# A change to a kernel

A Trainium2 kernel in raw Bass. Each change is traced through the code before it is run; then its result is given, and at the end why.

## The inputs

From the reference program:

~~~python
kernel_name = 'mk_seq_postln_d1_jaxref_r8_093476'
_drawn_inputs = setup_inputs
def setup_inputs(seed: int=0):
    np.random.seed(seed)
    _w = jnp.asarray
    def _L0_attn_setup():
        import jax, jax.numpy as jnp
        import numpy as np
        HIDDEN = 256
        HEADS = 16
        HEAD_DIM = HIDDEN // HEADS
        NEG = -10000000000.0
        key = jax.random.key(seed)
        k1, k2, k3 = jax.random.split(key, 3)
        x = jax.random.normal(k1, (2, 256, HIDDEN), dtype=jnp.float32)
        w_qkv = jax.random.normal(k2, (HIDDEN, 3 * HIDDEN), dtype=jnp.float32) / np.sqrt(HIDDEN)
        w_out = jax.random.normal(k3, (HIDDEN, HIDDEN), dtype=jnp.float32) / np.sqrt(HIDDEN)
        return {'x': x, 'w_qkv': w_qkv, 'w_out': w_out}
    _L0_attn_in = _L0_attn_setup()
    def _L0_ffn_setup():
        import jax, jax.numpy as jnp
        import numpy as np
        NUM_EXPERTS = 32
        TOP_K = 4
        HIDDEN = 256
        INTER = 96
        key = jax.random.key(seed)
        k1, k2, k3, k4 = jax.random.split(key, 4)
        hidden_states = jax.random.normal(k1, (4, 64, HIDDEN), dtype=jnp.float32)
        gate = jax.random.normal(k2, (HIDDEN, NUM_EXPERTS), dtype=jnp.float32) * 0.02
        gate_up_proj = jax.random.normal(k3, (NUM_EXPERTS, HIDDEN, 2 * INTER), dtype=jnp.float32) * 0.02
        down_proj = jax.random.normal(k4, (NUM_EXPERTS, INTER, HIDDEN), dtype=jnp.float32) * 0.02
        return {'hidden_states': hidden_states, 'gate': gate, 'gate_up_proj': gate_up_proj, 'down_proj': down_proj}
    _L0_ffn_in = _L0_ffn_setup()
    _d = {'L0_attn_x': _L0_attn_in['x'], 'L0_attn_w_qkv': _L0_attn_in['w_qkv'], 'L0_attn_w_out': _L0_attn_in['w_out'], 'L0_ffn_gate': _L0_ffn_in['gate'], 'L0_ffn_gate_up_proj': _L0_ffn_in['gate_up_proj'], 'L0_ffn_down_proj': _L0_ffn_in['down_proj']}
    _x0 = _d['L0_attn_x']
    _d['L0_attn_x'] = jax.random.normal(jax.random.fold_in(jax.random.key(seed), 1), (4, 512, 256), dtype=_x0.dtype)
    del _x0
    return _d
def setup_inputs(seed=0):
    import zlib
    import numpy as np
    out = dict(_drawn_inputs(seed))
    spreads = {}
    factors = {'L0_ffn_gate': 8.0, 'L0_ffn_gate_up_proj': 8.0, 'L0_ffn_down_proj': 8.0}
    for name, (base, spread) in spreads.items():
        noise = np.random.default_rng([zlib.crc32(name.encode()), seed]).standard_normal(out[name].shape)
        drawn = base * np.exp(spread * noise) if base else spread * noise
        out[name] = jnp.asarray(drawn.astype(out[name].dtype))
    for name, factor in factors.items():
        out[name] = (out[name] * factor).astype(out[name].dtype)
    return out
~~~

## The kernel

This version passes the check below. Parts that the changes do not touch are left out, as marked.

~~~python
from contextlib import ExitStack
import concourse.bass as bass
from concourse import mybir
ALU = mybir.AluOpType
ACT = mybir.ActivationFunctionType
AX = mybir.AxisListType
F32 = mybir.dt.float32
BF16 = mybir.dt.bfloat16
I32 = mybir.dt.int32
B, S, D = 4, 512, 256
H, HD = 16, 16
NE, FF = 32, 96
NT = B * S // 128
EPS = 1e-5
RG = 3
LAG = 4
NPT = 4
TOPK = 4
HALF = 64
CAP = B * S + HALF
ROW = D + 4
NXG = 22
WROW = 4 * FF + D
# ... lines 24 to 26 left out
NY = 22
PADDING = 1 << 20
LN_EXP_SET = 6
PAIRS = 8 * B
# ... lines 31 to 46 stand in the diff
    agenda = []
    def put(slot, *units):
        agenda.extend((slot, u) for u in units)
        agenda.sort(key=lambda entry: entry[0])
    def follow(slot, u):
# ... lines 52 to 64 left out
        elif u[0] == "proj":
            drain = u[1] == B - 2
            put(slot + 1, ("dev", u[1]))
            for n, step in enumerate(("fix", "find", "mark")):
                put(slot + (2 if drain else 2 + 2 * n), (step, u[1]))
            put(slot + (3 if drain else 9), ("ln", u[1]))
            put(slot + (8 if drain else 10), ("place", u[1]))
            put(slot + (9 if drain else 12), ("slots", u[1]))
# ... lines 73 to 78 stand in the diff
                put(slot + 7, ("etable",))
        elif u[0] == "find":
            assert all(r[1] >= u[1] - 1 or r[3] for r in rows), "weights of rows that are still to come"
    def run_slot(slot, most):
        due = [entry for entry in agenda if entry[0] <= slot]
# ... lines 84 to 118 left out
    for lo, n, slot in WEIGHTS:
# ... lines 120 to 154 left out
class Steps:
    def __init__(self):
        self.n = 0
    def one(self):
        self.n += 1
        return 1
def build(nc, x, w_qkv, w_out, gate, gup, dwn, out):
    ctx = ExitStack()
    with ctx:
        def sb(name, shape, dt):
            return ctx.enter_context(nc.sbuf_tensor(name, shape, dt))
        def sem(name):
            return ctx.enter_context(nc.semaphore(name))
# ... lines 168 to 171 left out
        def at(name, shape, dt):
            n = 2 if dt == BF16 else 4
            for d in shape[1:]:
                n *= d
            t = nc.alloc_sbuf_tensor_at(name, shape, dt, offset=place[0])
            place[0] += (n + 63) // 64 * 64
            assert place[0] <= base + region, (name, place[0] - base)
            return t
        X = sb("X", [128, NT, D], F32)
# ... lines 181 to 184 left out
        MV = sb("MV", [128, NT, 2], F32)
        RS = sb("RS", [128, NT], F32)
        RZ = sb("RZ", [128, NT], F32)
        VE = sb("VE", [128, NT], F32)
        idf = sb("idf", [128, 128], F32)
# ... lines 190 to 193 left out
        WOT = sb("WOT", [128, 2, D], F32)
        XP = sb("XP", [128, 4, TOPK, ROW], F32)
# ... lines 196 to 199 left out
        OH = sb("OH", [128, 16, NE], F32)
        MB = sb("MB", [128, NT, NE], BF16)
# ... lines 202 to 209 left out
        jcol = sb("jcol", [128, 1], F32)
        jnext = sb("jnext", [128, 1], F32)
        within = sb("within", [128, 2], F32)
        ones = sb("ones", [128, 128], BF16)
        low = sb("low", [128, 128], BF16)
        ui = sb("ui", [NE, 3 * NE], BF16)
        onef = sb("onef", [128, 128], F32)
        pad = sb("pad", [128, ROW], F32)
        NC = sb("NC", [NE, 1], F32)
        NI = sb("NI", [NE, 2], I32)
        NB = sb("NB", [NE, 128], BF16)
        EB = sb("EB", [NE, 128], BF16)
        EU = sb("EU", [NE, 3], F32)
        UB = sb("UB", [NE, 128], BF16)
        SN = sb("SN", [NE, 1], F32)
# ... lines 225 to 234 stand in the diff
        place[0] = base + 6 * WROW * 4
        XT = at("XT", [128, 2, 2, S], F32)
        WQ = at("WQ", [128, 2, 3 * D], F32)
        PA = at("PA", [128, 2, 3, 512], BF16)
        RE = at("RE", [128, 2, 512], F32)
# ... lines 240 to 256 left out
        XG = at("XG", [128, NXG, ROW], F32)
        XGT = at("XGT", [128, 2, 2, 2, 128], F32)
        SG = at("SG", [128, 2, FF], F32)
        HH = at("HH", [128, 4, FF], F32)
        HT = at("HT", [FF, 2, 2, 128], F32)
        Y = at("Y", [128, NY, D], F32)
# ... lines 263 to 272 stand in the diff
        YK = nc.dram_tensor("scratch_y", [B * S * TOPK, D], F32)
        xr = x.rearrange("b (t p) d -> p (b t) d", p=128)
        outr = out.rearrange("b (t p) d -> p (b t) d", p=128)
        w3 = W[:, :].rearrange("p (x n) -> p x n", x=NE)
        ykr = YK[:, :].rearrange("(t p k) d -> p t k d", p=128, k=TOPK)
# ... lines 278 to 280 left out
        bank = {}
# ... lines 282 to 300 left out
        misc_free = [sem(f"misc_free{k}") for k in range(2)]
# ... lines 302 to 304 left out
        max_full, max_free = sem("max_full"), sem("max_free")
        nm_in = [sem(f"nm_in{r}") for r in range(2)]
        st_full, st_exp, st_mask = sem("st_full"), sem("st_exp"), sem("st_mask")
        pv_full, raw_out, sum_recip = sem("pv_full"), sem("raw_out"), sem("sum_recip")
        ln_var, ln_rs, ln_bias, ln_out = sem("ln_var"), sem("ln_rs"), sem("ln_bias"), sem("ln_out")
        top_diff, top_exp, top_mask = sem("top_diff"), sem("top_exp"), sem("top_mask")
        row_of = sem("row_of")
# ... lines 312 to 318 stand in the diff
        gu_full, sg_out, hh_out = sem("gu_full"), sem("sg_out"), sem("hh_out")
        ht_full, ht_out = sem("ht_full"), sem("ht_out")
        y_full, y_out = sem("y_full"), sem("y_out")
        wg_out, wd_out, diag_out = sem("wg_out"), sem("wd_out"), sem("diag_out")
        yk_out = [sem(f"yk_out{r}") for r in range(NY)]
        yl_in = [sem(f"yl_in{a}") for a in range(NT // 2)]
        late_sum, early_sum, x_sum = sem("late_sum"), sem("early_sum"), sem("x_sum")
        out_done = sem("out_done")
        def full(u):
            k, n = bank[u]
            return misc_full[k], n + 1
        def free(u):
            k, n = bank[u]
            return misc_free[k], n + 1
        def wait_misc(e, u):
            k, n = bank[u]
            if n:
                e.wait_ge(misc_free[k], n)
        def wait_const(e, *names):
            e.wait_ge(consts, max(READY[n] for n in names))
# ... lines 339 to 347 left out
        def wait_all_rows(e):
            for q in range(4):
                e.wait_ge(xs_out[q], 64 * B)
        def pair_scores(u, h0, whole, both, two):
            if u < 2:
                return [(h0 + u, whole, 0)]
# ... lines 354 to 366 stand in the diff
                skip_runtime_bounds_check_because="counts of rows and experts bound what the tables hold")[1]
        block = ctx.enter_context(nc.Block())
        @block.sync
        def _(e):
            slot = {}
# ... lines 372 to 385 stand in the diff
                    e.dma_start(X[:, 0:4, :], xr[:, 0:4, :]).then_inc(x_in[0], 16)
                    e.dma_start(WQ[:, :, :], w_qkv.rearrange("(c p) n -> p c n", p=128)).then_inc(wq_in, 16)
                    wait_const(e, "ones")
                    for n in range(2):
                        for r in range(RG):
                            e.dma_start(KS[r][96 + n:97 + n, :, :].rearrange("p h (q c) -> p (h q) c", c=128),
                                        ones[0:32, :]).then_inc(one_in, 16)
# ... lines 393 to 422 left out
                elif kind == "w":
# ... lines 424 to 439 left out
                    e.dma_start(w3[0:FF, lo:lo + n, 4 * FF:WROW],
                                dwn[lo:lo + n].rearrange("x p n -> p x n")).then_inc(w_in, 16)
                elif kind == "nmout":
                    s, = a
                    g, h0 = s // 2, 4 * (s % 2)
                    e.wait_ge(*free(("sendmax", s)))
                    wait_st_group(e, g - RG)
                    for n in range(2):
# ... lines 448 to 454 stand in the diff
                    for j in range(EARLY):
                        load_tile(j)
                elif kind == "lead":
                    n, = a
# ... lines 459 to 478 stand in the diff
            def keep_busy(n):
                for _ in range(n):
                    e.matmul(PS[:, 0, :], idb[:, :], idb[:, :].unsqueeze(1).broadcast_to([128, 4, 128]), start=True,
                             stop=True)
            idle = {("norm", B - 1, 3): 3, ("att", B - 1, 1): 4, ("proj", B - 1, 0): 3, ("place", B - 1): 20,
                    ("ends",): 11, ("table",): 7}
            for u in plan:
# ... lines 486 to 489 left out
                if kind in MISC:
                    k = 6 + bank[u][0]
                    done = misc_full[bank[u][0]]
# ... lines 493 to 660 left out
                elif kind == "ecount":
                    wait_misc(e, u)
                    e.wait_ge(top_mask, B - 1)
                    for tt in range(NT - 4):
                        t = e.matmul(PS[0:NE, k, 0:1], MB[:, tt, :], ones[:, 0:1], start=(tt == 0),
                                     stop=(tt == NT - 5))
                    t.then_inc(done, 1)
                elif kind == "eends":
# ... lines 669 to 677 stand in the diff
                    e.transpose(PS[0:2, k, 0:128], TF[:, 4:6], idf[:, :]).then_inc(done, 1)
                elif kind == "table":
                    wait_misc(e, u)
                    e.wait_ge(tile_at, 2)
                    e.transpose(PS[0:2, k, 0:128], TF[:, 4:6], idf[:, :])
                    e.wait_ge(twice_at, 1)
                    e.matmul(PS[:, k, 128:256], ones[:, :], SD, start=True, stop=True).then_inc(done, 1)
            reg = {}
            def transpose_rows(r):
                if r:
# ... lines 688 to 701 stand in the diff
                if r >= 2:
# ... lines 703 to 718 stand in the diff
            def transpose_hidden(r):
                if r:
                    e.wait_ge(ht_out, r)
                for j in (2 * r, 2 * r + 1):
                    e.wait_ge(hh_out, j + 1)
                    t = e.transpose(PS[0:FF, 1, 128 * (j % 2):128 * (j % 2) + 128], HH[:, j % 4, :], idf[:, :])
                t.then_inc(ht_full, 1)
            def down(r):
                if r >= 2:
# ... lines 728 to 743 stand in the diff
            e.wait_ge(w_in, 48 * kinds["w"])
            load_experts(0)
            transpose_rows(0)
            for r in range(ROUNDS + 1):
# ... lines 748 to 751 left out
                if r < ROUNDS:
                    gate_and_up(r)
# ... lines 754 to 767 stand in the diff
        def _(e):
            step = Steps()
# ... lines 770 to 773 left out
            def inverse_deviation(n, t, tiles):
                y = RS[:, t:t + tiles]
                e.wait_ge(ln_var, n)
                e.activation(y, VE[:, t:t + tiles], ACT.Ln).then_inc(act_step, step.one())
                e.wait_ge(act_step, step.n)
                e.activation(y, y, ACT.Exp, scale=-0.5).then_inc(ln_rs, 1)
            def scale_rows(n, t, tiles):
                e.wait_ge(ln_bias, n)
                for q in range(tiles):
                    e.activation(X[:, t + q, :], X[:, t + q, :], ACT.Identity, bias=RZ[:, t + q:t + q + 1],
                                 scale=RS[:, t + q:t + q + 1]).then_inc(ln_out, 1)
# ... lines 785 to 872 left out
            def results_out(r):
                e.wait_ge(y_full, r + 1)
                for j in (2 * r, 2 * r + 1):
                    if j >= NY:
                        e.wait_ge(yk_out[j % NY], 16 * (j // NY))
                at = 2 * r % NY
                e.activation(Y[:, at:at + 2, :].rearrange("p n d -> p (n d)"), PS[:, 2 + r % 2, :],
# ... lines 880 to 891 stand in the diff
            for r in range(ROUNDS + 1):
                if r:
                    hidden_out(r - 1)
                if r < ROUNDS:
                    silu(2 * r)
# ... lines 897 to 911 stand in the diff
            def variance(t, signal, value):
                e.wait_ge(signal, value)
                for q in range(2):
                    e.bn_stats(ST[:, t + q, :], X[:, t + q, :]).then_inc(dve_step, step.one())
                e.wait_ge(dve_step, step.n)
                for q in range(2):
                    e.bn_aggr(MV[:, t + q, :], ST[:, t + q, :]).then_inc(dve_step, step.one())
                e.wait_ge(dve_step, step.n)
                e.tensor_scalar(VE[:, t:t + 2], MV[:, t:t + 2, 1], EPS, None, ALU.add).then_inc(ln_var, 1)
            def refine(n, t, tiles):
                ve, y, z = VE[:, t:t + tiles], RS[:, t:t + tiles], RZ[:, t:t + tiles]
                e.wait_ge(ln_rs, n)
                e.scalar_tensor_tensor(out=z, in0=y, scalar=-0.5, in1=ve, op0=ALU.mult,
                                       op1=ALU.mult).then_inc(dve_step, step.one())
                e.wait_ge(dve_step, step.n)
                e.tensor_tensor(z, z, y, ALU.mult).then_inc(dve_step, step.one())
                e.wait_ge(dve_step, step.n)
                e.scalar_tensor_tensor(out=y, in0=z, scalar=1.5, in1=y, op0=ALU.add,
                                       op1=ALU.mult).then_inc(dve_step, step.one())
# ... lines 931 to 936 stand in the diff
            base_step = step.n
            for u in plan:
                kind, a = u[0], u[1:]
                if kind in MISC:
                    k = 6 + bank[u][0]
                    done = misc_free[bank[u][0]]
# ... lines 943 to 949 left out
                elif kind == "resid":
# ... lines 951 to 953 left out
                    k, done = 6 + bank["qk", b, m][0], misc_free[bank["qk", b, m][0]]
# ... lines 955 to 1115 left out
                elif kind == "ends":
# ... lines 1117 to 1122 left out
                    for n, (ends, sum_of) in enumerate(((0, onef[:, 0:NE]), (0, tiles), (0, early), (2, early))):
                        e.scalar_tensor_tensor(out=OH[:, n, :], in0=EN[:, NE * ends:NE * ends + NE],
                                               scalar=jcol[:, 0:1], in1=sum_of, op0=ALU.is_le, op1=ALU.mult,
                                               accum_out=TF[:, n:n + 1]).then_inc(dve_step, step.one())
                    e.scalar_tensor_tensor(out=OH[:, 4, :], in0=EN[:, 0:NE], scalar=jnext[:, 0:1], in1=short,
                                           op0=ALU.is_equal, op1=ALU.mult,
                                           accum_out=TF[:, 8:9]).then_inc(dve_step, step.one())
# ... lines 1130 to 1137 left out
                    e.scalar_tensor_tensor(out=TF[:, 6:7], in0=TF[:, 6:7], scalar=TF[:, 3:4], in1=TF[:, 7:8],
                                           op0=ALU.add, op1=ALU.mult).then_inc(dve_step, step.one())
                    e.tensor_tensor(TF[:, 9:10], TF[:, 9:10], TF[:, 7:8], ALU.add).then_inc(dve_step, step.one())
                    e.wait_ge(dve_step, step.n)
                    e.tensor_tensor(TF[:, 4:5], TF[:, 6:7], TF[:, 9:10], ALU.add).then_inc(dve_step, step.one())
# ... lines 1143 to 1169 stand in the diff
                    e.wait_ge(*free(u))
                    wait_const(e, "onef")
                    for n, sum_of in enumerate((onef[:, 0:NE], EN[:, NE:2 * NE])):
                        e.scalar_tensor_tensor(out=OH[:, n, :], in0=EN[:, 0:NE], scalar=jcol[:, 0:1], in1=sum_of,
# ... lines 1174 to 1197 stand in the diff
                                        ALU.mult).then_inc(twice_at, 1)
            def rows_out(r):
                e.wait_ge(xgt_full, r + 1)
# ... lines 1201 to 1204 left out
            def index_rows(r):
                if 2 * r == EARLY:
                    e.wait_ge(twice_at, 3)
                at, first = 2 * r % NXG, 2 * r - EARLY
                rows = XG[:, at:at + 2, D + 1:D + 2].bitcast(I32)
                e.tensor_tensor(rows, rows, TW[:, first:first + 2].unsqueeze(2), ALU.max).then_inc(index_out, 1)
            def multiply(j):
# ... lines 1212 to 1214 left out
                    e.wait_ge(ht_full, r - 1)
                e.scalar_tensor_tensor(out=HH[:, j % 4, :], in0=PS[:, 4 + j % 4, FF:2 * FF],
                                       scalar=XG[:, j % NXG, D:D + 1], in1=SG[:, j % 2, :], op0=ALU.mult,
# ... lines 1218 to 1259 stand in the diff
            e.memset(idf[:, :], 1.0).then_inc(consts, 1)
            wait_const_before("idf1")
            e.affine_select(out=idf[:, :], in_=idf[:, :], compare_op=ALU.is_equal, fill=0.0, base=0,
# ... lines 1263 to 1293 left out
            for u in plan:
# ... lines 1295 to 1307 left out
                elif kind == "rows":
                    b, q, n = a
                    tt = 4 * b + q
                    if n == 0:
# ... lines 1312 to 1319 left out
                        e.wait_ge(xp_weight, tt + 1)
                        e.wait_ge(row_of, b + 1)
                    e.indirect_dma_start(
                        out=XS[:, :], out_offset=bass.IndirectOffsetOnAxis(
                            ap=RI[:, b % 2, TOPK * q + n:TOPK * q + n + 1], axis=0),
                        in_=XP[:, q, n, :], in_offset=None).then_inc(xs_out[q], 16)
# ... lines 1326 to 1342 stand in the diff
    import concourse.bacc as _bacc
    from concourse import mybir as _mybir
    from concourse.bass_utils import run_bass_kernel_spmd as _run
# ... lines 1346 to 1355 left out
~~~

## The check

Each version is built for the chip and then run in the instruction-level simulator with its race detector on. The run must end, and the outputs must be finite and agree with the reference within bounds. A version can fail by a data race, a semaphore race, a deadlock, NaN or inf, wrong values, a read of memory that it has not written, or a refusal by the build. The simulator fills memory that was never written with NaN and refuses most reads of bytes that still belong to an earlier tile.

## Change 1, to the kernel above

~~~diff
--- before.py
+++ after.py
@@ -31,16 +31,19 @@
 SPLITS = ((0, 3, 0), (48, 2, 1), (80, 1, 2))
 QUADS = PAIRS // 2
 PV_TILES = [(0,), (1,), (3, 2)]
-EARLY = -(-((B - 1) * S * TOPK - 127 * NE) // 128) // 2 * 2
-TILES = EARLY + (B * S * TOPK // HALF + NE - 2 * EARLY) // 2
+LATE = -(-((B - 2) * S * TOPK - (HALF - 1) * NE) // HALF) // 4 * 2
+EARLY = (-(-((B - 1) * S * TOPK - (HALF - 1) * NE) // HALF) - 2 * LATE) // 4 * 2
+TILES = (B * S * TOPK // HALF + NE) // 4 * 2
+MIDDLE = TILES - EARLY - LATE
 TOGETHER = 8
 ROUNDS = TILES // 2
+ORDER = [*range(NT // 4, NT // 2), *range(NT // 4)]
 LEADS = 2
 CONSTS = ("ones", "idf1", "idf", "mneg0", "mneg", "idb", "low", "ui1", "ui2", "ui", "iot", "jcol", "jnext", "within", "ds", "onef",
           "pad0", "pad", "xp0", "v1")
 READY = {name: n + 1 for n, name in enumerate(CONSTS)}
 MISC = ("xt", "qk", "v", "xg", "wot", "wog", "sendmax", "norm", "att", "proj", "place", "count", "ends", "table",
-        "ecount", "eends", "etable")
+        "ecount", "eends", "etable", "lcount", "lends", "ltable")
 def make_plan():
     plan = [("inputs",), ("x", 1)]
     rows, placed = [], set()
@@ -73,6 +76,10 @@
             put(slot + (9 if drain else 12), ("lnexp", u[1]))
         elif u[0] == "slots":
             placed.add(u[1])
+            if u[1] == B - 3:
+                put(slot + 1, ("lcount",))
+                put(slot + 4, ("lends",))
+                put(slot + 7, ("ltable",))
             if u[1] == B - 2:
                 put(slot + 1, ("ecount",))
                 put(slot + 4, ("eends",))
@@ -225,10 +232,11 @@
         SB = sb("SB", [NE, 128], BF16)
         EN = OH[:, 8:13, :].rearrange("p q n -> p (q n)")
         TF = sb("TF", [128, 10], F32)
-        TI = WOT[0:2, 0, 0:2 * (TILES - EARLY)].bitcast(I32)
-        TW = WOT[:, 1, 128:128 + TILES - EARLY]
+        TI = WOT[0:2, 0, 0:2 * MIDDLE].bitcast(I32)
+        TW = WOT[:, 1, 128:128 + MIDDLE]
         SD = WOT[:, 1, 192:256].bitcast(BF16)
-        ETI = WOT[0:2, 1, 0:EARLY].bitcast(I32)
+        ETI = WOT[0:2, 1, 0:2 * EARLY].bitcast(I32)
+        LTI = WOT[0:2, 1, 2 * EARLY:2 * EARLY + 2 * LATE].bitcast(I32)
         DM = sb("DM", [1, 1], F32)
         W = at("W", [128, NE * WROW], F32)
         w_end = place[0]
@@ -263,10 +271,15 @@
         WG = at("WG", [128, 4, 4 * FF], F32)
         WD = at("WD", [128, 4, D], F32)
         assert place[0] <= at_at, "the buffers of the experts end before those of the last chain"
+        YE = at("YE", [128, 2, 2, TOPK, D], F32)
         place[0] = base
-        YL = at("YL", [128, NT // 2, 2, TOPK, D], F32)
+        YL = at("YL", [128, NT // 4, 2, TOPK, D], F32)
         DG = at("DG", [128, NT, 128], F32)
         assert place[0] <= w_end, "the diagonals end with the weights"
+        xp = XP[:, :, :, :].rearrange("p q k w -> p (q k w)")[:, 0:2 * 2 * TOPK * D]
+        xp = xp.rearrange("p (n q k d) -> p n q k d", n=2, q=2, k=TOPK)
+        RESULTS = [YL[:, n, :, :, :] for n in range(NT // 4)] + [YE[:, n, :, :, :] for n in range(2)]
+        RESULTS += [xp[:, n, :, :, :] for n in range(2)]
         PS = ctx.enter_context(nc.psum_tensor("PS", [128, 8, 512], F32))
         SC = nc.dram_tensor("scratch_qk", [2, B, 2, 3, HD, 8, S], BF16)
         XS = nc.dram_tensor("scratch_slots", [NE * CAP + 128, ROW], F32)
@@ -312,7 +325,7 @@
         xp_row, xp_drain, xp_weight, xp_index = (sem(n) for n in ("xp_row", "xp_drain", "xp_weight", "xp_index"))
         xs_out = [sem(f"xs_out{q}") for q in range(4)]
         lead_in = sem("lead_in")
-        tile_at, early_at, twice_at = sem("tile_at"), sem("early_at"), sem("twice_at")
+        tile_at, early_at, late_at, twice_at = sem("tile_at"), sem("early_at"), sem("late_at"), sem("twice_at")
         dve_step, act_step, pool_step = sem("dve_step"), sem("act_step"), sem("pool_step")
         xg_in = [sem(f"xg_in{r}") for r in range(NXG)]
         xgt_full, xgt_out, index_out = sem("xgt_full"), sem("xgt_out"), sem("index_out")
@@ -354,13 +367,24 @@
             if u < 4:
                 return [(h0 + u - 2, both, 0), (h0 + u - 2, 3 - whole, 384)]
             return [(h0, two, 0), (h0 + 1, two, 256)]
-        row_starts = {lo: range(lo, min(lo + TOGETHER, end)) for first, end in ((0, EARLY), (EARLY, TILES))
+        kinds_of_tiles = ((ETI, 0, EARLY), (TI, EARLY, EARLY + MIDDLE), (LTI, EARLY + MIDDLE, TILES))
+        row_starts = {lo: range(lo, min(lo + TOGETHER, end)) for _, first, end in kinds_of_tiles
                       for lo in range(first, end, TOGETHER)}
         def table_piece(row, half, tiles):
-            table, at = (ETI, 0) if tiles[0] < EARLY else (TI, half * (TILES - EARLY) - EARLY)
-            return table[row:row + 1, at + tiles[0]:at + tiles[-1] + 1]
-        def rows_landed(j):
-            return sum(16 if t < EARLY else 32 for t in range(j % NXG, j + 1, NXG))
+            for table, first, end in kinds_of_tiles:
+                if first <= tiles[0] < end:
+                    at = half * (end - first) - first
+                    return table[row:row + 1, at + tiles[0]:at + tiles[-1] + 1]
+        def wait_table(e, j):
+            if j == 0:
+                e.wait_ge(*free(("etable",)))
+            elif j == EARLY:
+                e.wait_ge(tile_at, 3)
+            elif j == EARLY + MIDDLE:
+                e.wait_ge(*free(("ltable",)))
+        def wait_results(e, end):
+            for r in range(NY):
+                e.wait_ge(yk_out[r], 16 * len(range(r, end, NY)))
         def row_values(engine, row, most=NE * CAP):
             return nc.values_load_multi_w_load_instructions(
                 row, engines=[engine], min_val=0, max_val=most,
@@ -372,14 +396,13 @@
             def load_tile(j):
                 if j >= NXG:
                     e.wait_ge(yk_out[(j - NXG) % NY], 16 * ((j - NXG) // NY + 1))
-                halves = 1 if j < EARLY else 2
-                rows = 128 // halves
-                for n in range(halves):
+                wait_table(e, j)
+                for n in range(2):
                     if j in row_starts:
                         slot.update(zip([(t, n) for t in row_starts[j]],
                                         row_values(mybir.EngineType.SP, table_piece(0, n, row_starts[j]))))
-                    e.dma_start(XG[rows * n:rows * n + rows, j % NXG, :],
-                                XS[bass.ds(slot[j, n], rows), :]).then_inc(xg_in[j % NXG], 16)
+                    e.dma_start(XG[HALF * n:HALF * n + HALF, j % NXG, :],
+                                XS[bass.ds(slot[j, n], HALF), :]).then_inc(xg_in[j % NXG], 16)
             for u in plan:
                 kind, a = u[0], u[1:]
                 if kind == "inputs":
@@ -448,7 +471,6 @@
                         e.dma_start(QS[g % RG][96 + n:97 + n, h0:h0 + 4, :].rearrange("p h (q c) -> p (h q) c", c=128),
                                     NM[:, s % 2, n, :]).then_inc(nm_in[s % 2], 16)
                 elif kind == "early":
-                    e.wait_ge(*free(("etable",)))
                     for q in range(4):
                         wait_rows(e, B - 1, q)
                     wait_pv(e, PAIRS - 1)
@@ -459,20 +481,21 @@
                     wait_const(e, "pad")
                     e.dma_start(XS[n * CAP:(n + LEADS) * CAP, :].rearrange("(x c) w -> c x w", x=LEADS)[0:HALF],
                                 pad[0:HALF, :].unsqueeze(1).broadcast_to([HALF, LEADS, ROW])).then_inc(lead_in, 16)
-            e.wait_ge(tile_at, 3)
             e.wait_ge(spare_in, 16)
             e.wait_ge(lead_in, 16 * NE // LEADS)
             wait_all_rows(e)
             for j in range(EARLY, TILES):
                 load_tile(j)
-            for r in range(NY):
-                e.wait_ge(yk_out[r], 16 * len(range(r, TILES, NY)))
-            for t in range(0, NT, 2):
+            for i, n in enumerate(ORDER):
+                if i == 0:
+                    wait_results(e, EARLY + MIDDLE)
+                elif n == 0:
+                    wait_results(e, TILES)
                 for q in range(2):
-                    e.dma_start(YL[:, t // 2, q, :, :], ykr[:, t + q, :, :]).then_inc(yl_in[t // 2], 16)
-            for t in range(0, NT, 2):
-                e.wait_ge(ln_out, t + 2)
-                e.dma_start(outr[:, t:t + 2, :], X[:, t:t + 2, :]).then_inc(out_done, 16)
+                    e.dma_start(RESULTS[n][:, q, :, :], ykr[:, 2 * n + q, :, :]).then_inc(yl_in[n], 16)
+            for i, n in enumerate(ORDER):
+                e.wait_ge(ln_out, 2 * i + 2)
+                e.dma_start(outr[:, 2 * n:2 * n + 2, :], X[:, 2 * n:2 * n + 2, :]).then_inc(out_done, 16)
             e.wait_ge(out_done, 16 * NT // 2)
         @block.tensor
         def _(e):
@@ -669,9 +692,28 @@
                     wait_misc(e, u)
                     wait_const(e, "ui")
                     e.wait_ge(early_at, 1)
+                    e.matmul(PS[:, k, 0:3 * NE], EB[:, :], ui[:, :], start=True, stop=True)
+                    e.matmul(PS[:, k, 3 * NE:4 * NE], UB[:, :], ui[:, NE:2 * NE], start=True, stop=True)
+                    e.matmul(PS[0:NE, k, 4 * NE:4 * NE + 1], ui[:, 0:NE], EB[:, 0:1], start=True,
+                             stop=True).then_inc(done, 1)
+                elif kind == "lcount":
+                    wait_misc(e, u)
+                    e.wait_ge(top_mask, B - 2)
+                    for tt in range(NT - 8):
+                        t = e.matmul(PS[0:NE, k, 0:1], MB[:, tt, :], ones[:, 0:1], start=(tt == 0),
+                                     stop=(tt == NT - 9))
+                    t.then_inc(done, 1)
+                elif kind == "lends":
+                    wait_misc(e, u)
+                    wait_const(e, "ui")
+                    e.wait_ge(late_at, 1)
                     e.matmul(PS[:, k, 0:2 * NE], EB[:, :], ui[:, 0:2 * NE], start=True, stop=True)
-                    e.matmul(PS[0:NE, k, 2 * NE:2 * NE + 1], ui[:, 0:NE], EB[:, 0:1], start=True,
+                    e.matmul(PS[0:NE, k, 4 * NE:4 * NE + 1], ui[:, 0:NE], EB[:, 0:1], start=True,
                              stop=True).then_inc(done, 1)
+                elif kind == "ltable":
+                    wait_misc(e, u)
+                    e.wait_ge(late_at, 2)
+                    e.transpose(PS[0:2, k, 0:128], TF[:, 4:6], idf[:, :]).then_inc(done, 1)
                 elif kind == "etable":
                     wait_misc(e, u)
                     e.wait_ge(early_at, 2)
@@ -688,14 +730,13 @@
                     e.wait_ge(xgt_out, r)
                 for n in range(2):
                     j = 2 * r + n
-                    e.wait_ge(xg_in[j % NXG], rows_landed(j))
+                    e.wait_ge(xg_in[j % NXG], 32 * (j // NXG + 1))
                     for c in range(2):
                         at = D * n + 128 * c
                         t = e.transpose(PS[:, 0, at:at + 128], XG[:, j % NXG, 128 * c:128 * c + 128], idf[:, :])
                 t.then_inc(xgt_full, 1)
             def load_experts(j):
-                if j == EARLY:
-                    e.wait_ge(tile_at, 3)
+                wait_table(e, j)
                 reg.update(zip(row_starts[j], row_values(mybir.EngineType.PE, table_piece(1, 0, row_starts[j]),
                                                          (NE - 1) * WROW)))
             def gate_and_up(r):
@@ -703,16 +744,12 @@
                     e.wait_ge(hh_out, 2 * r - 2)
                 e.wait_ge(xgt_out, r + 1)
                 for j in (2 * r, 2 * r + 1):
-                    cols = 128 if j < EARLY else HALF
-                    if j >= EARLY:
-                        e.wait_ge(wg_out, j - EARLY + 1)
+                    e.wait_ge(wg_out, j + 1)
                     for c in range(2):
-                        t = e.matmul(PS[0:cols, 4 + j % 4, 0:2 * FF], XGT[:, r % 2, j % 2, c, 0:cols],
-                                     W[:, bass.ds(reg[j] + 2 * FF * c, 2 * FF)], start=(c == 0), stop=(c == 1))
-                        if j >= EARLY:
-                            t = e.matmul(PS[HALF:128, 4 + j % 4, 0:2 * FF], XGT[:, r % 2, j % 2, c, HALF:128],
-                                         WG[:, j % 4, 2 * FF * c:2 * FF * c + 2 * FF], start=(c == 0),
-                                         stop=(c == 1))
+                        e.matmul(PS[0:HALF, 4 + j % 4, 0:2 * FF], XGT[:, r % 2, j % 2, c, 0:HALF],
+                                 W[:, bass.ds(reg[j] + 2 * FF * c, 2 * FF)], start=(c == 0), stop=(c == 1))
+                        t = e.matmul(PS[HALF:128, 4 + j % 4, 0:2 * FF], XGT[:, r % 2, j % 2, c, HALF:128],
+                                     WG[:, j % 4, 2 * FF * c:2 * FF * c + 2 * FF], start=(c == 0), stop=(c == 1))
                     t.then_inc(gu_full, 1)
                 if 2 * r + 2 in row_starts:
                     load_experts(2 * r + 2)
@@ -728,16 +765,13 @@
                     e.wait_ge(y_out, r - 1)
                 e.wait_ge(ht_out, r + 1)
                 for j in (2 * r, 2 * r + 1):
-                    cols = 128 if j < EARLY else HALF
                     at = D * (j % 2)
-                    t = e.matmul(PS[0:cols, 2 + r % 2, at:at + D], HT[:, r % 2, j % 2, 0:cols],
-                                 W[0:FF, bass.ds(reg[j] + 4 * FF, D)], start=True, stop=True)
-                    if j >= EARLY:
-                        e.wait_ge(wd_out, j - EARLY + 1)
-                        t = e.matmul(PS[HALF:128, 2 + r % 2, at:at + D], HT[:, r % 2, j % 2, HALF:128],
-                                     WD[0:FF, j % 4, :], start=True, stop=True)
+                    e.matmul(PS[0:HALF, 2 + r % 2, at:at + D], HT[:, r % 2, j % 2, 0:HALF],
+                             W[0:FF, bass.ds(reg[j] + 4 * FF, D)], start=True, stop=True)
+                    e.wait_ge(wd_out, j + 1)
+                    t = e.matmul(PS[HALF:128, 2 + r % 2, at:at + D], HT[:, r % 2, j % 2, HALF:128],
+                                 WD[0:FF, j % 4, :], start=True, stop=True)
                 t.then_inc(y_full, 1)
-            e.wait_ge(*free(("etable",)))
             e.wait_ge(max_free, 5 * PAIRS)
             e.wait_ge(st_exp, 5 * PAIRS)
             e.wait_ge(raw_out, QUADS)
@@ -754,14 +788,15 @@
                 if r:
                     down(r - 1)
             e.wait_ge(y_out, ROUNDS)
-            for t in range(NT):
-                e.wait_ge(diag_out, t + 1)
-                e.matmul(PS[:, t // 2, D * (t % 2):D * (t % 2) + D], DG[:, t, :], X[:, t, :], start=(t % 2 == 0),
-                         stop=False, skip_group_check=True)
-            for n in range(NT // 2):
+            for i, n in enumerate(ORDER):
+                for q in range(2):
+                    e.wait_ge(diag_out, 2 * i + q + 1)
+                    e.matmul(PS[:, n, D * q:D * q + D], DG[:, 2 * n + q, :], X[:, 2 * n + q, :], start=(q == 0),
+                             stop=False, skip_group_check=True)
+            for n in ORDER:
                 e.wait_ge(yl_in[n], 32)
                 for r in range(2):
-                    t = e.matmul(PS[:, n, :].rearrange("p (q d) -> p q d", q=2), idf[:, :], YL[:, n, :, r, :],
+                    t = e.matmul(PS[:, n, :].rearrange("p (q d) -> p q d", q=2), idf[:, :], RESULTS[n][:, :, r, :],
                                  start=False, stop=(r == 1), skip_group_check=True)
                 t.then_inc(early_sum, 1)
         @block.scalar
@@ -880,12 +915,11 @@
                              ACT.Copy).then_inc(y_out, 1)
             reg = {}
             def copy_down(j):
-                if j == EARLY:
-                    e.wait_ge(tile_at, 3)
+                wait_table(e, j)
                 if j in row_starts:
                     reg.update(zip(row_starts[j], row_values(mybir.EngineType.Activation,
                                                              table_piece(1, 1, row_starts[j]), (NE - 1) * WROW)))
-                if j >= EARLY + 4:
+                if j >= 4:
                     e.wait_ge(y_full, j // 2 - 1)
                 e.activation(WD[0:FF, j % 4, :], W[0:FF, bass.ds(reg[j] + 4 * FF, D)], ACT.Copy).then_inc(wd_out, 1)
             e.wait_ge(w_in, 48 * kinds["w"])
@@ -897,15 +931,15 @@
                     silu(2 * r + 1)
                 if r:
                     results_out(r - 1)
-                if EARLY <= 2 * r < TILES:
+                if r < ROUNDS:
                     copy_down(2 * r)
                     copy_down(2 * r + 1)
             table_set()
-            for t in range(0, NT + 2, 2):
-                if t < NT:
-                    inverse_deviation(B + t // 2 + 1, t, 2)
-                if t:
-                    scale_rows(B + t // 2, t - 2, 2)
+            for i, n in enumerate(ORDER):
+                inverse_deviation(B + i + 1, 2 * n, 2)
+                if i:
+                    scale_rows(B + i, 2 * ORDER[i - 1], 2)
+            scale_rows(B + NT // 2, 2 * ORDER[-1], 2)
         @block.vector
         def _(e):
             step = Steps()
@@ -931,6 +965,33 @@
                 e.wait_ge(dve_step, step.n)
                 e.scalar_tensor_tensor(out=z, in0=MV[:, t:t + tiles, 0], scalar=-1.0, in1=y, op0=ALU.mult,
                                        op1=ALU.mult).then_inc(ln_bias, 1)
+            def count_halves(u, taken, signal):
+                k, done = 6 + bank[u][0], misc_free[bank[u][0]]
+                e.wait_ge(*full(u))
+                e.tensor_copy(NI[:, 0:1], PS[0:NE, k, 0:1]).then_inc(done, 1)
+                e.wait_ge(*free(u))
+                e.tensor_scalar(NI[:, 1:2], NI[:, 0:1], 6, None, ALU.logical_shift_right).then_inc(dve_step, step.one())
+                e.wait_ge(dve_step, step.n)
+                if taken is None:
+                    e.tensor_copy(NC[:, 0:1], NI[:, 1:2]).then_inc(dve_step, step.one())
+                else:
+                    e.tensor_tensor(NC[:, 0:1], NI[:, 1:2], taken, ALU.subtract).then_inc(dve_step, step.one())
+                e.wait_ge(dve_step, step.n)
+                wait_const(e, "ui")
+                e.tensor_scalar(EB[:, :], ones[0:NE, :], NC[:, 0:1], None, ALU.mult).then_inc(signal, 1)
+            def share_halves(k, tiles):
+                e.tensor_scalar(EU[:, 0:1], PS[0:NE, k, 4 * NE:4 * NE + 1], 2.0 * tiles, None,
+                                ALU.min).then_inc(dve_step, step.one())
+                e.tensor_scalar(EU[:, 1:2], PS[0:NE, k, 4 * NE:4 * NE + 1], NC[:, 0:1], 2.0 * tiles, ALU.subtract,
+                                ALU.min).then_inc(dve_step, step.one())
+            def whole_starts(signal):
+                e.tensor_scalar(TF[:, 7:8], TF[:, 0:1], float(CAP), float(HALF), ALU.mult,
+                                ALU.add).then_inc(dve_step, step.one())
+                e.wait_ge(dve_step, step.n)
+                e.scalar_tensor_tensor(out=TF[:, 4:5], in0=TF[:, 6:7], scalar=float(HALF), in1=TF[:, 7:8],
+                                       op0=ALU.mult, op1=ALU.add).then_inc(dve_step, step.one())
+                e.tensor_scalar(TF[:, 5:6], TF[:, 0:1], float(NE - 1), float(WROW), ALU.min,
+                                ALU.mult).then_inc(signal, 1)
             weights_step, found = {}, {}
             wait_const(e, "iot")
             e.tensor_scalar(BASE[:, 1, :], iot[:, :], float(CAP), float(HALF), ALU.mult, ALU.add).then_inc(dve_step, step.one())
@@ -1143,27 +1204,14 @@
                     e.tensor_scalar(TF[:, 5:6], TF[:, 0:1], float(NE - 1), float(WROW), ALU.min,
                                     ALU.mult).then_inc(tile_at, 1)
                     e.tensor_scalar(SD, idf[:, :], TF[:, 8:9], None, ALU.mult).then_inc(twice_at, 1)
-                elif kind == "ecount":
-                    e.wait_ge(*full(u))
-                    e.tensor_copy(NI[:, 0:1], PS[0:NE, k, 0:1]).then_inc(done, 1)
-                    e.wait_ge(*free(u))
-                    e.tensor_scalar(NI[:, 1:2], NI[:, 0:1], 7, None,
-                                    ALU.logical_shift_right).then_inc(dve_step, step.one())
-                    e.wait_ge(dve_step, step.n)
-                    e.tensor_copy(NC[:, 0:1], NI[:, 1:2]).then_inc(dve_step, step.one())
-                    e.wait_ge(dve_step, step.n)
-                    wait_const(e, "ui")
-                    e.tensor_scalar(EB[:, :], ones[0:NE, :], NC[:, 0:1], None, ALU.mult).then_inc(early_at, 1)
-                elif kind == "eends":
-                    e.wait_ge(*full(u))
-                    e.tensor_scalar(EU[:, 0:1], PS[0:NE, k, 2 * NE:2 * NE + 1], float(EARLY), None,
-                                    ALU.min).then_inc(dve_step, step.one())
-                    e.tensor_scalar(EU[:, 1:2], PS[0:NE, k, 2 * NE:2 * NE + 1], NC[:, 0:1], float(EARLY),
-                                    ALU.subtract, ALU.min).then_inc(dve_step, step.one())
+                elif kind == "lcount":
+                    count_halves(u, None, late_at)
+                elif kind == "lends":
+                    e.wait_ge(*full(u))
+                    share_halves(k, LATE)
                     e.tensor_copy(EN[:, 0:2 * NE], PS[:, k, 0:2 * NE]).then_inc(done, 1)
                     e.wait_ge(dve_step, step.n)
-                    e.tensor_scalar(EU[:, 2:3], EU[:, 0:1], EU[:, 1:2], 128.0 / HALF, ALU.subtract,
-                                    ALU.mult).then_inc(dve_step, step.one())
+                    e.tensor_tensor(EU[:, 2:3], EU[:, 0:1], EU[:, 1:2], ALU.subtract).then_inc(dve_step, step.one())
                     e.wait_ge(dve_step, step.n)
                     e.tensor_scalar(UB[:, :], ones[0:NE, :], EU[:, 2:3], None,
                                     ALU.mult).then_inc(dve_step, step.one())
@@ -1174,24 +1222,47 @@
                                                op0=ALU.is_le, op1=ALU.mult,
                                                accum_out=TF[:, n:n + 1]).then_inc(dve_step, step.one())
                     e.wait_ge(dve_step, step.n)
-                    e.scalar_tensor_tensor(out=TF[:, 2:3], in0=jcol[:, :], scalar=TF[:, 1:2], in1=onef[:, 0:1],
-                                           op0=ALU.subtract, op1=ALU.mult).then_inc(dve_step, step.one())
-                    e.tensor_scalar(TF[:, 3:4], TF[:, 0:1], float(CAP), float(HALF), ALU.mult,
-                                    ALU.add).then_inc(dve_step, step.one())
-                    e.wait_ge(dve_step, step.n)
-                    e.scalar_tensor_tensor(out=TF[:, 4:5], in0=TF[:, 2:3], scalar=128.0, in1=TF[:, 3:4],
-                                           op0=ALU.mult, op1=ALU.add).then_inc(dve_step, step.one())
-                    e.tensor_scalar(TF[:, 5:6], TF[:, 0:1], float(NE - 1), float(WROW), ALU.min,
-                                    ALU.mult).then_inc(early_at, 1)
+                    e.tensor_tensor(TF[:, 6:7], jcol[:, :], TF[:, 1:2], ALU.subtract).then_inc(dve_step, step.one())
+                    whole_starts(late_at)
+                elif kind == "ecount":
+                    count_halves(u, EU[:, 2:3], early_at)
+                elif kind == "eends":
+                    e.wait_ge(*full(u))
+                    share_halves(k, EARLY)
+                    e.tensor_copy(EN[:, 0:4 * NE], PS[:, k, 0:4 * NE]).then_inc(done, 1)
+                    e.wait_ge(dve_step, step.n)
+                    e.scalar_tensor_tensor(out=EU[:, 2:3], in0=EU[:, 0:1], scalar=EU[:, 1:2], in1=EU[:, 2:3],
+                                           op0=ALU.subtract, op1=ALU.add).then_inc(dve_step, step.one())
+                    e.wait_ge(dve_step, step.n)
+                    e.tensor_scalar(UB[:, :], ones[0:NE, :], EU[:, 2:3], None,
+                                    ALU.mult).then_inc(dve_step, step.one())
+                    e.wait_ge(*free(u))
+                    wait_const(e, "onef")
+                    tiles, late = EN[:, NE:2 * NE], EN[:, 3 * NE:4 * NE]
+                    for n, (ends, sum_of) in enumerate(((0, onef[:, 0:NE]), (0, tiles), (0, late), (2, late))):
+                        e.scalar_tensor_tensor(out=OH[:, n, :], in0=EN[:, NE * ends:NE * ends + NE],
+                                               scalar=jcol[:, 0:1], in1=sum_of, op0=ALU.is_le, op1=ALU.mult,
+                                               accum_out=TF[:, n:n + 1]).then_inc(dve_step, step.one())
+                    e.wait_ge(dve_step, step.n)
+                    e.scalar_tensor_tensor(out=TF[:, 6:7], in0=jcol[:, :], scalar=TF[:, 1:2], in1=TF[:, 2:3],
+                                           op0=ALU.subtract, op1=ALU.subtract).then_inc(dve_step, step.one())
+                    e.wait_ge(dve_step, step.n)
+                    e.tensor_tensor(TF[:, 6:7], TF[:, 6:7], TF[:, 3:4], ALU.add).then_inc(dve_step, step.one())
+                    whole_starts(early_at)
                 elif kind == "etable":
                     e.wait_ge(*full(u))
-                    e.tensor_copy(ETI, PS[0:2, k, 0:EARLY]).then_inc(done, 1)
+                    e.tensor_copy(ETI.rearrange("p (n j) -> p j n", n=2), PS[0:2, k, 0:2 * EARLY]
+                                  .rearrange("p (j n) -> p j n", n=2)).then_inc(done, 1)
+                elif kind == "ltable":
+                    e.wait_ge(*full(u))
+                    e.tensor_copy(LTI.rearrange("p (n j) -> p j n", n=2), PS[0:2, k, 0:2 * LATE]
+                                  .rearrange("p (j n) -> p j n", n=2)).then_inc(done, 1)
                 elif kind == "table":
                     e.wait_ge(*full(u))
-                    e.tensor_copy(TI.rearrange("p (n j) -> p j n", n=2), PS[0:2, k, 0:2 * (TILES - EARLY)]
+                    e.tensor_copy(TI.rearrange("p (n j) -> p j n", n=2), PS[0:2, k, 0:2 * MIDDLE]
                                   .rearrange("p (j n) -> p j n", n=2)).then_inc(tile_at, 1)
                     wait_const(e, "within")
-                    twice = PS[:, k, 128:128 + 2 * (TILES - EARLY)].rearrange("p (j n) -> p n j", n=2)
+                    twice = PS[:, k, 128:128 + 2 * MIDDLE].rearrange("p (j n) -> p n j", n=2)
                     for n in range(2):
                         e.tensor_scalar(TW[HALF * n:HALF * n + HALF, :], twice[HALF * n:HALF * n + HALF, n, :],
                                         within[HALF * n:HALF * n + HALF, n:n + 1], float(PADDING), ALU.is_gt,
@@ -1218,42 +1289,55 @@
                                        op1=ALU.mult).then_inc(hh_out, 1)
             reg = {}
             def copy_up(j):
-                if j == EARLY:
-                    e.wait_ge(tile_at, 3)
+                wait_table(e, j)
                 if j in row_starts:
                     reg.update(zip(row_starts[j], row_values(mybir.EngineType.DVE, table_piece(1, 1, row_starts[j]),
                                                              (NE - 1) * WROW)))
-                if j >= EARLY + 4:
+                if j >= 4:
                     e.wait_ge(gu_full, j - 3)
                 e.tensor_copy(WG[:, j % 4, :], W[:, bass.ds(reg[j], 4 * FF)]).then_inc(wg_out, 1)
             e.wait_ge(w_in, 48 * kinds["w"])
+            copy_up(0)
+            copy_up(1)
             rows_out(0)
             for r in range(ROUNDS):
                 if r + 1 < ROUNDS:
                     rows_out(r + 1)
                 multiply(2 * r)
                 multiply(2 * r + 1)
-                if 2 * r >= EARLY:
+                if EARLY <= 2 * r < EARLY + MIDDLE:
                     index_rows(r)
-                if EARLY <= 2 * r + 2 < TILES:
+                if r + 1 < ROUNDS:
                     copy_up(2 * r + 2)
                     copy_up(2 * r + 3)
             e.wait_ge(y_full, ROUNDS)
-            for t in range(NT):
-                e.tensor_scalar(DG[:, t, :], idf[:, :], RS[:, t:t + 1], None, ALU.mult).then_inc(diag_out, 1)
-            for t in range(0, NT + 2, 2):
-                if t < NT:
-                    e.wait_ge(early_sum, t // 2 + 1)
-                    e.wait_ge(late_sum, t // 2 + 1)
-                    for q in range(2):
-                        e.scalar_tensor_tensor(out=X[:, t + q, :], in0=PS[:, t // 2, D * q:D * q + D],
-                                               scalar=RZ[:, t + q:t + q + 1], in1=YL[:, t // 2, q, 2, :],
-                                               op0=ALU.add, op1=ALU.add).then_inc(x_sum, 1)
-                    variance(t, x_sum, t + 2)
-                if t:
-                    refine(B + t // 2, t - 2, 2)
+            for n in ORDER:
+                for t in (2 * n, 2 * n + 1):
+                    e.tensor_scalar(DG[:, t, :], idf[:, :], RS[:, t:t + 1], None, ALU.mult).then_inc(diag_out, 1)
+            for i, n in enumerate(ORDER):
+                e.wait_ge(early_sum, i + 1)
+                e.wait_ge(late_sum, i + 1)
+                for q in range(2):
+                    t = 2 * n + q
+                    e.scalar_tensor_tensor(out=X[:, t, :], in0=PS[:, n, D * q:D * q + D], scalar=RZ[:, t:t + 1],
+                                           in1=RESULTS[n][:, q, 2, :], op0=ALU.add, op1=ALU.add).then_inc(x_sum, 1)
+                variance(2 * n, x_sum, 2 * i + 2)
         @block.gpsimd
         def _(e):
+            step = Steps()
+            def refine(n, t, tiles):
+                ve, y, z = VE[:, t:t + tiles], RS[:, t:t + tiles], RZ[:, t:t + tiles]
+                e.wait_ge(ln_rs, n)
+                e.scalar_tensor_tensor(out=z, in0=y, scalar=-0.5, in1=ve, op0=ALU.mult,
+                                       op1=ALU.mult).then_inc(pool_step, step.one())
+                e.wait_ge(pool_step, step.n)
+                e.tensor_tensor(z, z, y, ALU.mult).then_inc(pool_step, step.one())
+                e.wait_ge(pool_step, step.n)
+                e.scalar_tensor_tensor(out=y, in0=z, scalar=1.5, in1=y, op0=ALU.add,
+                                       op1=ALU.mult).then_inc(pool_step, step.one())
+                e.wait_ge(pool_step, step.n)
+                e.scalar_tensor_tensor(out=z, in0=MV[:, t:t + tiles, 0], scalar=-1.0, in1=y, op0=ALU.mult,
+                                       op1=ALU.mult).then_inc(ln_bias, 1)
             def wait_const_before(name):
                 e.wait_ge(consts, READY[name])
             e.memset(ones[:, :], 1.0).then_inc(consts, 1)
@@ -1326,17 +1410,20 @@
             last_row = e.to_reg(B * S * TOPK - 1)
             for j in range(TILES):
                 e.wait_ge(y_out, j // 2 + 1)
-                if j >= EARLY:
+                if EARLY <= j < EARLY + MIDDLE:
                     e.wait_ge(index_out, (j - EARLY) // 2 + 1)
                 e.indirect_dma_start(
                     out=YK[:, :], out_offset=bass.IndirectOffsetOnAxis(
                         ap=XG[:, j % NXG, D + 1:D + 2].bitcast(I32), axis=0),
                     in_=Y[:, j % NY, :], in_offset=None, bounds_check=last_row,
                     oob_is_err=False).then_inc(yk_out[j % NY], 16)
-            for n in range(NT // 2):
+            for i, n in enumerate(ORDER):
                 e.wait_ge(yl_in[n], 32)
-                e.tensor_tensor(YL[:, n, :, 2, :], YL[:, n, :, 2, :], YL[:, n, :, 3, :],
+                e.tensor_tensor(RESULTS[n][:, :, 2, :], RESULTS[n][:, :, 2, :], RESULTS[n][:, :, 3, :],
                                 ALU.add).then_inc(late_sum, 1)
+                if i:
+                    refine(B + i, 2 * ORDER[i - 1], 2)
+            refine(B + NT // 2, 2 * ORDER[-1], 2)
 _INS = ['L0_attn_x', 'L0_attn_w_qkv', 'L0_attn_w_out', 'L0_ffn_gate', 'L0_ffn_gate_up_proj', 'L0_ffn_down_proj']
 def kernel(**inputs):
     import numpy as _np
~~~

### Trace

**1. Hunks in order.**
- Constants: LATE, EARLY, MIDDLE, TILES, ORDER; three MISC kinds; three units planned after slots B-3.
- Tables: TI, TW and ETI resized, LTI added, all in WOT.
- YE added after WD; YL cut to 4 groups; groups 6 and 7 live in XP.
- Semaphore `late_at`; `kinds_of_tiles`, `wait_table`, `wait_results`.
- SP: every tile is two 64-row DMAs; result loads and stores follow ORDER.
- PE: lcount, lends, ltable; eends widened; all tiles use W for the low half and WG/WD for the high half.
- ACT and DVE: copies for all tiles; the final chain in ORDER.
- Pool: `refine` moved there from DVE, counted on `pool_step`.

**2. Constants.** LATE: 4096-2016=2080, ceil over 64 is 33, 33//4*2=16. EARLY: 6144-2016=4128, ceil is 65, minus 32 is 33, giving 16. TILES=160//4*2=80, MIDDLE=48, ROUNDS=40. At most (8192+2016)/64 = 159 halves exist. After 32 late and 32 early ones, at most 95 remain, and MIDDLE holds 96. Batches 0-1 guarantee 33 full halves and batches 0-2 guarantee 65, so both full-half tables always fill.

**3. Tables in WOT.** Row part 1 holds ETI at 0:32, LTI at 32:64, TW at 128:176 and SD at 192:256. TI takes 0:96 of part 0. Nothing overlaps. The last reader of WOT as weights is in omitted lines. `table_piece` for half 1 of tile 64 uses at=16-64, so columns 16:24 of LTI, as written by the "(n j)" copy.

**4. Late table.** `lcount` waits `top_mask` 2 and sums tiles 0..7. `count_halves` shifts by 6 and puts NC in EB. TF0 is the number of experts ended, TF1 the sum of their halves, TF6=j-TF1. `whole_starts` gives expert*CAP+64+64*TF6. The largest start needed is below NE*CAP. PE waits `late_at` 2, raised by the TF5 write, which follows the TF4 write on the same DVE queue.

**5. Early table.** NC becomes floor(count/64) minus EU2, the late share. Does PE read a stable UB? The eends matmul waits `early_at` 1, raised after DVE passed its `dve_step` wait for the lends UB write. DVE rewrites UB only after full(eends), raised by the last matmul, and matmuls complete in order. Columns 0:96 take EB by `ui`, 96:128 UB, 128:129 the ends; EN has 160 columns. TF3-TF2 sums late shares over starts ≤ j minus ends ≤ j, provided block 2 of `ui` is the exclusive sum as the existing `ends` code uses it. That leaves exactly the current expert's late share. EU2 becomes the total taken, in halves, the unit in which the old factor 128/HALF delivered it to `ends`.

**6. Plan order.** With p the slot of proj B-3: lcount p+13, lends p+16, ltable p+19. ecount touches NI, NC and EB, while ltable reads TF only. eends rewrites TF after ltable was read on DVE. The batch spacing and bank assignment are omitted.

**7. SP loads.** Tiles 0..15 each add 32 to `xg_in[j]`; PE waits 32*(j//22+1): tile 0 is 32, tile 22 is 64, tile 79 (slot 13) is 128. The etable wait has moved into `load_tile(0)`, ahead of the first register load. Tile 16 waits `tile_at` 3, tile 64 the ltable copy.

**8. PE, ACT and DVE loop.** DVE does copies 0 and 1 before `rows_out(0)`. At r=0 PE waits `wg_out` 1 and 2: available. ACT at r=0 copies WD 0 and 1 after silu; `down(0)`, in PE's round 1, waits `wd_out` 1 and 2. Middle trip r=20: DVE copy 42 waits `gu_full` 39 (tile 38 has released slot 2), and ACT copy 40 waits `y_full` 19, meaning tiles 36 and 37 are done. Last trip: PE needs `wg_out` 80 and DVE made copies 78 and 79 at r=38; ACT copies 78 and 79 at r=39, ahead of `down(39)`. No cycle.

**9. WG written earlier.** Could DVE's copy 0 overwrite an attention buffer still in use? Late in its plan come `ends` and `table`, each behind PE results that follow the last attention work, and it then waits `w_in`. ACT's first WD write comes after `gu_full`, behind PE's waits on `max_free`, `st_exp` and `raw_out`. The assertion keeps WG and WD below the last chain's buffers. The exact overlay is in omitted lines.

**10. Results read before late tiles finish.** `wait_results(64)` asks `yk_out[0]` for 48 (tiles 0, 22, 44). Can tile 66 help meet 48 early? ACT writes its Y only after `yk_out[0]` ≥ 48, so no. Tiles 64..79 hold full halves of batches 0-1, whose YK rows are t 0..7; SP first reads n=4..7, t 8..15. The byte sets are disjoint. A scatter beside loads of other rows of one DRAM tensor matches the existing overlap of early XS loads with the last batch's row scatters. n=0 follows `wait_results(80)`.

**11. Destinations.** YL 32768 plus DG 8192 bytes is below W's 81920. The XP view takes 4096 of 4160 elements, and `wait_all_rows` precedes it. YE adds 16384 bytes over the last chain; a `yk_out` wait for tile 63 is behind Pool, ACT, PE and DVE. Its upper bound is `region`, which is omitted, so the sum cannot be formed.

**12. Duplicate indices.** `index_rows` runs for 16 ≤ 2r < 64, TW columns 0..47, and `index_out` reaches 24. Pool waits (j-16)//2+1, at most 24. Late rows need no masking, being full halves.

**13. Final chain.** PE waits `diag_out` 2i+q+1 in the order DVE writes. Banks are n; the first matmul in each clears, q=1 overwrites its clear columns and the sums accumulate. DVE item i waits both sums at i+1. ACT item i waits `ln_var` B+i+1. Pool refines item i-1 at `ln_rs` B+i, after issuing sum i, so DVE is never starved. The last refine is B+8 and SP's last wait on `ln_out` is 16.

**14. Refine on Pool.** Operands MV, RS, RZ and VE are all SBUF; GpSimd's PSUM ban is not touched. Each dependent op waits `pool_step`, as the Trainium skill's GPSIMD page asks where other cores' partitions are read. DVE read RZ for this item before `ln_var`. Any earlier use of `pool_step` is unseen; no printed line increments it. The skill does not say whether `scalar_tensor_tensor` is barred there.

**15. Weighing.** No printed line gives a fault. The riskiest new access is SP's read of YK groups 4..7 during the late scatters, closed by `wait_results(e, EARLY + MIDDLE)` and the late count over `NT - 8` tiles. Residual risk lies in the region size, the overlay and Pool legality. The forecast is a pass.

Verdict before the run: it passes the check (chance of passing: 77 in 100).

### Result

The version was refused by the build.

~~~text
ValueError: I-12811: Engine Pool is invalid for TensorScalarPtr instruction. Must be DVE. A scalar_tensor_tensor runs only on the Vector engine (DVE), and the compiler refuses the program. Use nc.vector.scalar_tensor_tensor
  line 1440, in kernel: build(nc, *args)
  line 1325, in build: @block.gpsimd
  line 1425, in _: refine(B + i, 2 * ORDER[i - 1], 2)
  line 1331, in refine: e.scalar_tensor_tensor(out=z, in0=y, scalar=-0.5, in1=ve, op0=ALU.mult,
~~~

## Trying a fix

The build refuses the first `scalar_tensor_tensor` in the `refine` that the change added under `@block.gpsimd`: the message calls it a TensorScalarPtr instruction, which is invalid on Pool and must be DVE. The call reached is the one for item i-1, `refine(B + i, 2 * ORDER[i - 1], 2)`. That helper holds three such operations: z from y and ve, the new y, and the bias written to RZ. The closing call for `ORDER[-1]` would emit the same three. Moving `refine` to Pool set the fault off; having its operands in SBUF does not help. A repair must run the refinement on DVE. The Vector block still defines `refine`, counted on `dve_step`, so both calls return there in ORDER, after the variance of item i, and the Pool copy goes.

~~~diff
--- before.py
+++ after.py
@@ -1323,20 +1323,9 @@
                                            in1=RESULTS[n][:, q, 2, :], op0=ALU.add, op1=ALU.add).then_inc(x_sum, 1)
                 variance(2 * n, x_sum, 2 * i + 2)
+                if i:
+                    refine(B + i, 2 * ORDER[i - 1], 2)
+            refine(B + NT // 2, 2 * ORDER[-1], 2)
         @block.gpsimd
         def _(e):
-            step = Steps()
-            def refine(n, t, tiles):
-                ve, y, z = VE[:, t:t + tiles], RS[:, t:t + tiles], RZ[:, t:t + tiles]
-                e.wait_ge(ln_rs, n)
-                e.scalar_tensor_tensor(out=z, in0=y, scalar=-0.5, in1=ve, op0=ALU.mult,
-                                       op1=ALU.mult).then_inc(pool_step, step.one())
-                e.wait_ge(pool_step, step.n)
-                e.tensor_tensor(z, z, y, ALU.mult).then_inc(pool_step, step.one())
-                e.wait_ge(pool_step, step.n)
-                e.scalar_tensor_tensor(out=y, in0=z, scalar=1.5, in1=y, op0=ALU.add,
-                                       op1=ALU.mult).then_inc(pool_step, step.one())
-                e.wait_ge(pool_step, step.n)
-                e.scalar_tensor_tensor(out=z, in0=MV[:, t:t + tiles, 0], scalar=-1.0, in1=y, op0=ALU.mult,
-                                       op1=ALU.mult).then_inc(ln_bias, 1)
             def wait_const_before(name):
                 e.wait_ge(consts, READY[name])
@@ -1422,7 +1411,4 @@
                 e.tensor_tensor(RESULTS[n][:, :, 2, :], RESULTS[n][:, :, 2, :], RESULTS[n][:, :, 3, :],
                                 ALU.add).then_inc(late_sum, 1)
-                if i:
-                    refine(B + i, 2 * ORDER[i - 1], 2)
-            refine(B + NT // 2, 2 * ORDER[-1], 2)
 _INS = ['L0_attn_x', 'L0_attn_w_qkv', 'L0_attn_w_out', 'L0_ffn_gate', 'L0_ffn_gate_up_proj', 'L0_ffn_down_proj']
 def kernel(**inputs):
~~~

No `scalar_tensor_tensor` remains in the printed Pool lines. ACT's item i-1 raises `ln_rs` to B+i without needing its own bias, so DVE cannot deadlock there, and `ln_bias` still ends at B+8. No buffer is added, and the build had already passed the space assertions. What the refusal may have hidden is a run-time fault: the YK reads beside late scatters, the early WG writes, or the omitted plan spacing. That leaves a pass likely, not certain. Chance of passing: 77 in 100.

The patched version passed the check.

The run confirms that the refusal is gone and that the final chain passes the check with its refinement on DVE; the patched version was not run on a chip. The patch cures the fault but gives up the move of `refine` to Pool; the rest of the change stays. "A repair must run the refinement on DVE" is too strong: the message bars `scalar_tensor_tensor`, and Pool's `late_sum` line already issues `tensor_tensor`, so a rewrite on Pool with operations that the build accepts there was another place to mend.

## Why change 1 failed

The rule that decides the case comes from the build's message: a `scalar_tensor_tensor` is accepted on the Vector engine alone. Before the change, the final chain called the `refine` defined in the vector block, so its instructions were issued where the builder accepts them. Neither SBUF operands nor correct waits make an opcode legal on another engine.

On a chip. The build refuses this version, so no program exists and nothing reaches a chip.

The trace in hindsight. Step 14 went wrong. It reached the right place and asked whether `scalar_tensor_tensor` is barred on Pool, then left the point open. Step 15 named Pool legality among the residual risks, yet forecast a pass. Its "No printed line gives a fault" is false: the `scalar_tensor_tensor` lines added under `@block.gpsimd` are printed, and they are the fault. The trace checked operand memory and waits, but had no printed ground for taking an instruction used on DVE as legal on Pool. The printed parts of the kernel before the change issue every `scalar_tensor_tensor` from the vector block. That is a sign of risk, though only the builder's rule decides it.

Step 1's "`refine` moved there from DVE" is also loose: the vector block keeps its definition, and only the calls of the final chain moved. The patched version relies on that definition.

To carry over. When a change moves a helper to another engine's block, check each opcode in it against what that engine accepts, apart from operands and waits. On Pool, `scalar_tensor_tensor` is refused, while the `tensor_tensor` of the `late_sum` line is accepted.
